# A change to a kernel

A Trainium2 kernel in raw Bass. Each change is traced through the code before it is run; then its result is given, and at the end why.

## The inputs

From the reference program:

~~~python
kernel_name = 'mk_early_fusion_embed_d1_tok_img1024_r4_f5883f'
~~~

The reference program's inputs, by name, type and shape:

~~~text
x: float32 [8, 64, 256, 4]
x_txt: int32 [8, 77]
itok_BS_0_4096: int32 [8, 77]
fside_BS_delta_x1: float32 [8, 77]
fside_BS_delta_x2: float32 [8, 77]
fside_BS_delta_y1: float32 [8, 77]
fside_BS_delta_y2: float32 [8, 77]
L0_tok_Wq_w: float32 [64, 64]
L0_tok_Wq_b: float32 [64]
L0_tok_Wk_w: float32 [64, 64]
L0_tok_Wk_b: float32 [64]
L0_tok_Wv_w: float32 [64, 64]
L0_tok_Wv_b: float32 [64]
L0_tok_w_bias: float32 [256, 256]
L0_tok_out_w: float32 [256, 256]
L0_tok_out_b: float32 [256]
L0_tok_ln_g: float32 [256]
L0_tok_ln_b: float32 [256]
L0_tok_local_mask: bool [256, 256]
L0_txt_loc_embeds: float32 [4097, 256]
L0_attn_ln1_g: float32 [2, 256]
L0_attn_ln1_b: float32 [2, 256]
L0_attn_wq: float32 [2, 256, 1024]
L0_attn_wk: float32 [2, 256, 1024]
L0_attn_wv: float32 [2, 256, 1024]
L0_attn_mem_k: float32 [2, 16, 32, 64]
L0_attn_mem_v: float32 [2, 16, 32, 64]
L0_attn_pre_proj: float32 [2, 16, 16]
L0_attn_post_proj: float32 [2, 16, 16]
L0_attn_wo: float32 [2, 1024, 256]
L0_attn_bo: float32 [2, 256]
L0_attn_ln2_g: float32 [2, 256]
L0_attn_ln2_b: float32 [2, 256]
L0_attn_w1: float32 [2, 256, 1024]
L0_attn_b1: float32 [2, 1024]
L0_attn_w2: float32 [2, 1024, 256]
L0_attn_b2: float32 [2, 256]
L0_ffn_gate_w: float32 [256, 32]
L0_ffn_shared_gate_w: float32 [256, 512]
L0_ffn_shared_up_w: float32 [256, 512]
L0_ffn_shared_down_w: float32 [512, 256]
L0_ffn_routed_gate_w: float32 [32, 256, 512]
L0_ffn_routed_up_w: float32 [32, 256, 512]
L0_ffn_routed_down_w: float32 [32, 512, 256]
~~~

## The kernel

This version passes the check below. Parts that the changes do not touch are left out, as marked.

~~~python
from contextlib import ExitStack
import numpy as np
import concourse.bass as bass
from concourse import mybir
F32 = mybir.dt.float32
I32 = mybir.dt.int32
U32 = mybir.dt.uint32
U8 = mybir.dt.uint8
ALU = mybir.AluOpType
ACT = mybir.ActivationFunctionType
AX = mybir.AxisListType
B, F, L, HD, D = 8, 64, 256, 4, 256
S_TXT = 77
SEQ = L + S_TXT
H, DH, MEM = 16, 64, 32
KEYS = SEQ + MEM
TILE0 = (0, 96, 224)
TILE_N = (96, 128, 109)
ROWS = 8
BLOCKS = -(-SEQ // ROWS)
GROUP0 = (0, 12, 28, BLOCKS)
FULL_ROWS = MEM // ROWS
EXPERTS, HID = 32, 512
SLOT_TILES = EXPERTS + (B * SEQ - EXPERTS) // 128
BIG = 3.4028234663852886e38
EPS = 1e-5
def all_rows(vector, rows):
    return bass.AP(vector.tensor, vector.offset, [[0, rows], [1, vector.shape[-1]]])
def block_width(n):
    return min(MEM + ROWS * (n + 1), KEYS)
def tile_of(n):
    return sum(n >= g for g in GROUP0[1:3])
def layer_norm_stats(dve, stats, moments, source):
    dve.bn_stats(stats, source)
    dve.drain()
    return dve.bn_aggr(moments, stats)
def tokens_stage(nc, a, c, state_h, state_x):
    with ExitStack() as ctx:
# ... lines 39 to 45 stand in the diff
        ew = sb("ew", [128, 2, L])
        mask8 = sb("mask8", [128, 2, L // 4], I32)
        maskf = sb("maskf", [128, 2, L])
        w_out = sb("w_out", [128, 2, D])
        gain = sb("gain", [128, D])
        shift = sb("shift", [128, D])
        ekv = sb("ekv", [128, 2, 2, D])
        e_q = sb("e_q", [128, 2, L])
        dq = sb("dq", [128, 2, L])
        rq = sb("rq", [128, 2, L])
        y_t = sb("y_t", [128, 2, L])
        stats = sb("stats", [128, 6])
        mom = sb("mom", [128, 2])
        rstd = sb("rstd", [128, 1])
        half = sb("half", [128, 1])
        xn = sb("xn", [128, D])
        xg = sb("xg", [128, D])
        ids = sb("ids", [S_TXT, B, 2], I32)
        idf = sb("idf", [S_TXT, B, 2])
        pad = sb("pad", [S_TXT, B, 2])
        idx = sb("idx", [S_TXT, B, 2], U32)
        fr = sb("fr", [S_TXT, 4, B])
        w4 = sb("w4", [S_TXT, 4, B])
        emb = sb("emb", [S_TXT, 2, D])
        mixed = sb("mixed", [S_TXT, D])
        p_kv = ps("p_kv", [128, 2, HD, 2, 64])
        p_q = ps("p_q", [128, 2, L])
        p_num = ps("p_num", [128, 2, L])
# ... lines 74 to 80 stand in the diff
        ek_done = sem("t_ek_done")
        eq_done = sem("t_eq_done")
        ekv_done = sem("t_ekv_done")
        nd_full = sem("t_nd_full")
        y_done = sem("t_y_done")
        h_full = sem("t_h_full")
        mom_done = sem("t_mom_done")
        rstd_done = sem("t_rstd_done")
        gathered = sem("t_gathered")
        text_done = sem("t_text_done")
        text_moved = sem("t_text_moved")
# ... lines 92 to 99 stand in the diff
                loads = [(w_q[:, :], a["Wq"]), (w_kv[:, :], a["Wkv"]), (id_b[:, :, :], a["id_b"]),
                         (ew[:, :, :], a["w_bias_t"].rearrange("(s p) t -> p s t", p=128)),
                         (mask8[:, :, :], a["mask_t"].rearrange("(s p) t -> p s t", p=128)),
                         (w_out[:, :, :], a["out_w"].rearrange("(c p) n -> p c n", p=128)),
# ... lines 104 to 118 stand in the diff
                pool.memset(half[:, :], -0.5)
                pool.drain()
                pool.wait_ge(idx_done, 1)
                for b in range(B):
                    if b:
                        pool.wait_ge(text_done, b)
                    for j in range(2):
                        pool.indirect_dma_start(emb[:, j, :], None, a["embeds"],
                                                bass.IndirectOffsetOnAxis(ap=idx[:, b, j:j + 1], axis=0)).then_inc(gathered, 16)
                    for k, n in enumerate((96, 96, 128, 128, 32)):
                        pool.wait_ge(mom_done, 5 * b + k + 1)
                        pool.tensor_scalar(rstd[0:n, :], mom[0:n, 1:2], EPS, None, ALU.add)
                        pool.drain()
                        pool.tensor_tensor(rstd[0:n, :], rstd[0:n, :], half[0:n, :], ALU.pow).then_inc(rstd_done, 1)
            @block.tensor
# ... lines 134 to 150 stand in the diff
                            for s in range(2):
# ... lines 152 to 174 stand in the diff
                dve.wait_ge(loaded, 16 * NLOAD)
                dve.tensor_copy(maskf[:, :, :], mask8[:, :, :].bitcast(U8))
                dve.tensor_copy(idf[:, :, :], ids[:, :, :]).then_inc(chain, 2)
                dve.drain()
                dve.tensor_tensor(ew[:, :, :], ew[:, :, :], maskf[:, :, :], ALU.mult).then_inc(chain, 1)
                dve.tensor_scalar(pad[:, :, :], idf[:, :, :], -1.0, 4097.0, ALU.is_equal, ALU.mult)
                dve.drain()
                dve.tensor_tensor(idx[:, :, :], idf[:, :, :], pad[:, :, :], ALU.add).then_inc(idx_done, 1)
# ... lines 183 to 188 stand in the diff
                    for s in range(2):
                        last = dve.tensor_tensor(ekv[:, s, 0, :].rearrange("p (h d) -> p h d", h=HD), p_kv[:, s, :, 1, :],
# ... lines 191 to 197 stand in the diff
                    dve.drain()
                    dve.tensor_tensor(y_t[:, :, :], p_num[:, :, :], rq[:, :, :], ALU.mult).then_inc(y_done, 1)
                    dve.wait_ge(gathered, 32 * b + 32)
                    dve.tensor_scalar(mixed[:, :], emb[:, 0, :], w4[:, 0, bass.ds(b, 1)], None, ALU.mult)
                    for k in range(1, 4):
                        dve.drain()
                        last = dve.scalar_tensor_tensor(mixed[:, :], emb[:, 1, :], w4[:, k, bass.ds(b, 1)], mixed[:, :], ALU.mult, ALU.add)
                    last.then_inc(text_done, 1)
                    k = 0
                    for g, n in enumerate((96, 128, 32)):
                        dve.drain()
                        dve.wait_ge(h_full, 3 * b + g + 1)
                        layer_norm_stats(dve, stats[0:n, :], mom[0:n, :], p_h[0:n, g, 0:D]).then_inc(mom_done, 1)
                        k += 1
                        dve.wait_ge(rstd_done, 5 * b + k)
                        dve.tensor_scalar(xn[0:n, :], p_h[0:n, g, 0:D], mom[0:n, 0:1], rstd[0:n, :], ALU.subtract, ALU.mult)
                        dve.drain()
                        dve.tensor_tensor(xg[0:n, :], xn[0:n, :], gain[0:n, :], ALU.mult)
                        dve.drain()
                        if g == 2:
                            dve.tensor_tensor(state_h[0:n, b, g, :], xg[0:n, :], shift[0:n, :], ALU.add)
                            dve.drain()
                            dve.wait_ge(text_moved, 16 * b + 16)
                            break
                        dve.tensor_tensor(state_h[0:n, b, g, :], xg[0:n, :], shift[0:n, :], ALU.add)
                        dve.drain()
                        layer_norm_stats(dve, stats[0:n, :], mom[0:n, :], state_h[0:n, b, g, :]).then_inc(mom_done, 1)
                        k += 1
                        dve.wait_ge(rstd_done, 5 * b + k)
                        dve.tensor_scalar(state_x[0:n, b, g, :], state_h[0:n, b, g, :], mom[0:n, 0:1], rstd[0:n, :],
                                          ALU.subtract, ALU.mult)
                        dve.drain()
                    n = TILE_N[2]
                    dve.tensor_scalar(xn[0:n, :], state_h[0:n, b, 2, :], 1.0, None, ALU.mult)
                    dve.drain()
                    layer_norm_stats(dve, stats[0:n, :], mom[0:n, :], xn[0:n, :])
                    dve.drain()
                    dve.tensor_copy(c["mom_last"][0:n, b, :], mom[0:n, :])
                    dve.drain().then_inc(b_done, 1)
        last_done = sem("t_last_done")
        with nc.Block() as block:
            rs = sb("rs_last", [128, B])
            mh = sb("mh_last", [128, B])
            n = TILE_N[2]
            @block.gpsimd
            def _(pool):
                pool.memset(mh[:, :], -0.5)
                pool.tensor_scalar(rs[0:n, :], c["mom_last"][0:n, :, 1], EPS, None, ALU.add)
                pool.drain()
                pool.tensor_tensor(rs[0:n, :], rs[0:n, :], mh[0:n, :], ALU.pow).then_inc(last_done, 1)
            @block.vector
            def _(dve):
                dve.wait_ge(last_done, 1)
                for b in range(B):
                    dve.tensor_scalar(state_x[0:n, b, 2, :], state_h[0:n, b, 2, :], c["mom_last"][0:n, b, 0:1], rs[0:n, b:b + 1],
                                      ALU.subtract, ALU.mult)
PAIRS = BLOCKS // 2
RING = 3
AHEAD = 3
PARTS = {"T": 2, "K": 8, "V": 2, "Q": 8, "PV": 8, "WO": 1, "T2": 2, "F1": 8, "F2": 1}
THIS, NEXT, LAST = range(3)
def body_plan():
    items = [[] for _ in range(PAIRS)]
    def pieces(kind, g, who=THIS):
        return [(kind, g, p, who) for p in range(PARTS[kind])]
    def stats(g, who, second):
# ... lines 264 to 271 stand in the diff
    items[7] += add(2, LAST, 1) + pieces("PV", 0)
    items[8] += pieces("K", 2)
    items[9] += add(0, THIS, 0) + stats(0, THIS, 1)
    items[10] += pieces("Q", 2) + pieces("T2", 0)
    items[11] += pieces("F1", 0)
    items[12] += add(0, THIS, 1)
# ... lines 278 to 288 stand in the diff
    opening = [x for x in sum(items, []) if x[3] == NEXT]
    ending = [x for x in sum(items, []) if x[3] == LAST]
    body = sum(items, [])
    def numbered(order, kinds):
        return {x: i for i, x in enumerate(x for x in order if x[0] in kinds)}
    place, place0, place9 = [numbered(x, PARTS) for x in (body, opening, ending)]
    ln_no, ln_no0, ln_no9 = [numbered(x, ("LN",)) for x in (body, opening, ending)]
    x_no, x_no9 = numbered(body, ("X",)), numbered(ending, ("X",))
    N_PIECES, N_LN, N_X = len(place), len(ln_no), len(x_no)
    PIECES0, LN0 = len(place0), len(ln_no0)
    assert N_PIECES % 2 == 0 and PIECES0 % 2 == 0 and PAIRS % RING == 0
    tails = [p for p in range(PAIRS) if block_width(2 * p) < 128 * (tile_of(2 * p) + 1)]
    with ExitStack() as ctx:
        sb = lambda n, s, d=F32: ctx.enter_context(nc.sbuf_tensor(n, s, d))
        ps = lambda n, s, d=F32: ctx.enter_context(nc.psum_tensor(n, s, d))
        sem = lambda n: ctx.enter_context(nc.semaphore(n))
        ident = c["ident"]
        wqkv = sb("wqkv", [128, 2, 3, 1024])
        wo = sb("wo", [128, 8, D])
        w1 = sb("w1", [128, 2, 1024])
        w2 = sb("w2", [128, 8, D])
        mem_v = sb("mem_v", [MEM, 1024])
        mem_k = sb("mem_k", [128, 2, 8, MEM])
        rows1 = sb("rows1", [1, 2, D])
        ones1 = sb("ones1", [1, 128])
        gb1 = sb("gb1", [128, 2, 2])
        gb2 = sb("gb2", [128, 2, 2])
        b1 = sb("b1", [128, 8])
        mixb = sb("mixb", [128, 2, 2, H])
        eye8 = sb("eye8", [128, ROWS])
        diag = sb("diag", [128, ROWS])
        mixes = sb("mixes", [128, 2, 2, H, ROWS])
        pre_mix = sb("pre_mix", [128, 128])
        post_mix = sb("post_mix", [128, 128])
        k_t = sb("k_t", [128, 8, KEYS])
        v = sb("v", [128, 3, 1024])
        q_bd = sb("q_bd", [128, 16, 8, 32])
        xn = sb("xn_a", [128, D])
        xn_t = sb("xn_t", [128, 2, MEM + 336])
        xn2_t = sb("xn2_t", [128, 2, 128])
        dots = sb("dots", [128, 2, KEYS])
        mixed = sb("mixed_a", [128, 2 * RING, KEYS])
        work = sb("work", [128, 2, KEYS])
        vals = sb("vals", [128, 2 * RING, 8, 8])
        nmax = sb("nmax", [128, 2 * RING])
        rsum = sb("rsum", [128, 2 * RING])
        rinv = sb("rinv", [128, 2 * RING])
        kept = sb("kept", [128, 2, KEYS])
        prob = sb("prob", [128, 2 * RING, 384])
        post = sb("post", [128, 2 * RING, 128])
        attn_t = sb("attn_t", [128, 4, H, 128])
        wide_t = sb("wide_t", [128, 8, 128])
        delta = sb("delta", [128, D])
        junk = sb("junk_a", [128, D])
        s1 = sb("s1", [128, 1])
        s2 = sb("s2", [128, 1])
        nmean = sb("nmean", [128, 1])
        var = sb("var", [128, 1])
        rstd = sb("rstd_a", [128, 1])
        nmr = sb("nmr", [128, 1])
        half, eps, minus, per, nper, carry_p, carry_a, carry_b, carry_v = [sb(k, [128, 1]) for k in (
            "half_a", "eps_a", "minus_a", "per_a", "nper_a", "carry_p", "carry_a", "carry_b", "carry_v")]
        zeros = sb("zeros_a", [128, 384])
        p_dots = ps("p_dots", [128, 2, 512])
        p_mix = ps("p_mix", [128, 2, 512])
        p_post = ps("p_post", [128, 2, 512])
        p_any = ps("p_any", [128, 2, 512])
        w_a, w_b, s_c, s_set, s_mixes = sem("a_weights_a"), sem("a_weights_b"), sem("a_consts"), sem("a_set"), sem("a_mixes")
        dots_full, dots_out, mix_full, mix_out, max_ready, nmax_ready, exp_ready, prob_ready, post_scaled, post_full, attn_out = [
            sem("a_" + k) for k in ("dots_full", "dots_out", "mix_full", "mix_out", "max_ready", "nmax_ready", "exp_ready",
                                    "prob_ready", "post_scaled", "post_full", "attn_out")]
        mask_ready, threshold_ready, selected, premix_ready = [
            sem("a_" + k) for k in ("mask_ready", "threshold_ready", "selected", "premix_ready")]
        piece_full, piece_out, x_added = sem("a_piece_full"), sem("a_piece_out"), sem("a_x_added")
        s1_ready, mean_ready, s2_ready, rstd_ready, xn_ready = [sem("a_" + k) for k in ("s1", "mean", "s2", "rstd", "xn")]
        NA, NB = 5, 6
        def counts(it):
            return (it * PAIRS + AHEAD, it * N_PIECES + PIECES0, it * N_LN + LN0, it * N_X + 1)
        def out_count(mode, it, x):
            if mode == "opening":
                return place0[x] + 1
            return counts(it)[1] + (place if mode == "body" else place9)[x] + 1
        def pipeline(mode, engine, start, middle, item):
# ... lines 372 to 379 left out
            else:
                for s in range(PAIRS):
                    if s:
                        start(s)
                    for x in items[s]:
# ... lines 385 to 389 left out
        def run(engine, program):
            program("opening", 0)
            with engine.Fori(0, 2 * B) as it:
# ... lines 393 to 401 left out
        with nc.Block() as block:
            @block.sync
            def _(sp):
                for dst, src in ((eye8[:, :], a["eye8"]), (diag[:, :], a["diag"]), (ones1[:, :], a["ones"][:, 0:128]),
                                 (mem_k[:, :, :, :], a["mem_k"])):
                    sp.dma_start(dst, src).then_inc(s_c, 16)
                for l in range(2):
                    for j, name in enumerate(("pre", "post")):
                        m = a[name][l]
                        src = bass.AP(m.tensor, m.offset, [[H, H], [0, ROWS], [1, H]])
                        sp.dma_start(mixb[:, l, j, :], src).then_inc(s_c, 16)
                def load_a(l):
                    for dst, src in ((wqkv[:, :, 1, :], a["wk"][l].rearrange("(c p) n -> p c n", p=128)),
# ... lines 415 to 417 left out
                        sp.dma_start(dst, src).then_inc(w_a, 16)
                def load_b(l):
                    for dst, src in ((wo[:, :, :], a["wo"][l].rearrange("(c p) n -> p c n", p=128)),
# ... lines 421 to 423 left out
                        sp.dma_start(dst, src).then_inc(w_b, 16)
                load_a(0)
                load_b(0)
                sp.wait_ge(piece_out, counts(B - 1)[1] + place[("V", 1, 1, THIS)] + 1)
                load_a(1)
                sp.wait_ge(piece_out, counts(B)[1] + place[("F2", 2, 0, LAST)] + 1)
                load_b(1)
            @block.gpsimd
            def _(pool):
# ... lines 433 to 437 left out
                for q in (nmax_ready, mask_ready, prob_ready):
                    pool.sem_inc(q, AHEAD)
                pool.sem_inc(x_added, 1)
                pool.drain().then_inc(s_set, 1)
                def program(mode, it):
# ... lines 443 to 447 left out
                    def select(p):
# ... lines 449 to 456 left out
                        for n in (2 * p, 2 * p + 1):
                            r6, w = n % (2 * RING), block_width(n)
                            pool.tensor_tensor(kept[:, n % 2, 0:w], kept[:, n % 2, 0:w], mixed[:, r6, 0:w], ALU.add)
# ... lines 460 to 465 left out
                    def start(s):
# ... lines 467 to 480 left out
                        if p >= 0:
                            pool.wait_ge(mix_out, pairs + p + 1)
                            for n in (2 * p, 2 * p + 1):
                                d0, w = MEM + ROWS * (n % BLOCKS), block_width(n % BLOCKS)
                                m = mixed[:, n % (2 * RING), d0:w]
                                pool.tensor_tensor(m, m, diag[:, 0:w - d0], ALU.add)
# ... lines 487 to 489 left out
                    def item(x):
                        kind, g, p, who = x
                        n = TILE_N[g]
                        if kind == "X":
# ... lines 494 to 496 left out
                            pool.tensor_tensor(h, h, delta[0:n, :], ALU.add)
                            pool.drain().then_inc(x_added, 1)
                        elif kind == "LN":
# ... lines 500 to 505 left out
                            pool.tensor_tensor(rstd[0:n, :], var[0:n, :], eps[0:n, :], ALU.add)
# ... lines 507 to 515 left out
            def _(pe):
                pe.sem_inc(dots_full, AHEAD)
                pe.sem_inc(mix_full, AHEAD)
                pe.sem_inc(post_full, AHEAD)
                pe.wait_ge(s_c, 16 * 8)
                pe.wait_ge(s_set, 1)
                def program(mode, it):
# ... lines 523 to 531 left out
                    def start(s):
# ... lines 533 to 544 left out
                        if mode == "opening" and p == 0:
                            out(("Q", 0, 7, NEXT))
                        if mode == "body" and p == PAIRS:
                            out(("Q", 0, 7, NEXT))
                        if mode == "body" and 2 * p in GROUP0[1:3]:
                            out(("Q", tile_of(2 * p), 7, THIS))
# ... lines 551 to 566 left out
                    def item(x):
# ... lines 568 to 571 left out
                        n, t0 = TILE_N[g], TILE0[g]
# ... lines 573 to 575 left out
                        if kind in ("T", "T2"):
                            if p == 0:
                                if who == NEXT and mode == "body":
                                    pe.wait_ge(w_a, layer_next * (16 * NA) + 16 * NA)
                                pe.wait_ge(xn_ready, lns + lno[("LN", g, 0 if kind == "T" else 1, who)] + 1)
                            last = pe.transpose(bank[:, 0:n], xn[0:n, 128 * p:128 * p + 128], ident[0:n, 0:n])
                        elif kind == "K":
                            if p == 0 and ("T", g, 1, who) in where:
                                out(("T", g, 1, who))
                            for j in range(2):
                                last = pe.matmul(bank[:, 0:n], wqkv[:, j, 1, 128 * p:128 * p + 128], xn_t[:, j, MEM + t0:MEM + t0 + n],
                                                 start=(j == 0), stop=(j == 1))
                        elif kind == "V":
# ... lines 589 to 592 left out
                            if g == 0:
                                last = pe.matmul(bank[0:m, :], ident[0:MEM, 0:128], mem_v[:, 512 * p:512 * p + 512], start=False, stop=True)
                        elif kind == "Q":
                            m = 8 * (-(-n // 8))
                            for j in range(2):
                                last = pe.matmul(bank[:, 0:m], wqkv[:, j, 0, 128 * p:128 * p + 128], xn_t[:, j, MEM + t0:MEM + t0 + m],
                                                 start=(j == 0), stop=(j == 1))
                        elif kind == "PV":
                            if p == 0 and who == LAST:
# ... lines 602 to 611 left out
                        elif kind in ("WO", "F2"):
                            if kind == "WO":
                                src, w, r = wide_t, wo, 0
                                out(("PV", g, 7, who))
                                if mode == "body" and who == THIS and g == 0:
                                    pe.wait_ge(w_b, (it // B) * (16 * NB) + 16 * NB)
                                if who == LAST:
                                    pe.wait_ge(w_b, 16 * NB)
                            else:
                                src, w, r = wide_t, w2, 1
                                out(("F1", g, 7, who))
# ... lines 623 to 625 left out
                        elif kind == "F1":
                            if p == 0:
                                out(("T2", g, 1, who))
# ... lines 629 to 634 left out
            def _(act):
                for q in (dots_out, mix_out, exp_ready, post_scaled, attn_out):
                    act.sem_inc(q, AHEAD)
                act.wait_ge(s_set, 1)
                act.wait_ge(s_mixes, 1)
                def program(mode, it):
# ... lines 641 to 691 left out
                    def item(x):
                        kind, g, p, who = x
                        n, t0 = TILE_N[g], TILE0[g]
                        rows = state_x[0:n, slot[who], g, :]
                        if kind == "MK":
# ... lines 697 to 701 left out
                        if kind == "PM":
# ... lines 703 to 728 left out
                        if kind == "T":
                            last = act.activation(xn_t[:, p, MEM + t0:MEM + t0 + n], bank[:, 0:n], ACT.Identity,
                                                  scale=gb1[:, p, 0:1], bias=gb1[:, p, 1:2])
                        elif kind == "T2":
                            last = act.activation(xn2_t[:, p, 0:n], bank[:, 0:n], ACT.Identity, scale=gb2[:, p, 0:1], bias=gb2[:, p, 1:2])
                        elif kind == "K":
                            last = act.activation(k_t[:, p, MEM + t0:MEM + t0 + n], bank[:, 0:n], ACT.Copy)
# ... lines 736 to 738 left out
                        elif kind == "Q":
# ... lines 740 to 744 left out
                        elif kind == "PV":
                            last = act.activation(wide_t[:, p, 0:n], bank[:, 0:n], ACT.Copy)
                        elif kind == "F1":
# ... lines 748 to 755 left out
            def _(dve):
                for q in (max_ready, threshold_ready):
                    dve.sem_inc(q, AHEAD)
# ... lines 759 to 789 left out
def router_stage(nc, a, c, state_h, state_x, m):
    with ExitStack() as ctx:
        sb = lambda n, s, d=F32: ctx.enter_context(nc.sbuf_tensor(n, s, d))
        ps = lambda n, s, d=F32: ctx.enter_context(nc.psum_tensor(n, s, d))
        sem = lambda n: ctx.enter_context(nc.semaphore(n))
        ident = c["ident"]
# ... lines 796 to 817 left out
        stats = sb("stats_m", [128, 6])
# ... lines 819 to 831 left out
        before = sb("before", [128, EXPERTS])
# ... lines 833 to 854 left out
        def over_tiles(engine, first, tile, following):
# ... lines 856 to 860 left out
            with engine.Fori(0, B - 1) as b:
                entry(b, False)
            entry(B - 1, True)
        with nc.Block() as block:
            @block.sync
            def _(sp):
                for dst, src in ((gate[:, :, :], a["gate_w"].rearrange("(c p) n -> p c n", p=128)),
# ... lines 868 to 871 left out
                                 (ones_r[:, :], a["ones"][:, 0:128]), (ones_c[:, :], a["ones_c"])):
                    sp.dma_start(dst, src).then_inc(loaded, 16)
                sp.wait_ge(ready, 1)
                for k in range(ZC):
                    n = SLOT_TILES // ZC
                    sp.dma_start(m["xs"][128 * n * k:128 * n * (k + 1), :].rearrange("(t p) n -> p t n", p=128),
                                 zero[:, :].unsqueeze(1).broadcast_to([128, n, D])).then_inc(zeroed, 16)
                sp.wait_ge(zeroed, 16 * ZC)
            @block.gpsimd
            def _(pool):
# ... lines 882 to 889 left out
                with pool.Fori(0, B) as b:
                    t0 = pool.snap(b * 3)
                    for g in range(3):
                        n = TILE_N[g]
                        pool.wait_ge(mom_ready, t0 + g + 1)
                        pool.tensor_tensor(rstd[0:n, :], mom[0:n, 1:2], eps[0:n, :], ALU.add)
# ... lines 896 to 906 left out
            def _(pe):
                pe.wait_ge(loaded, 16 * NL)
                pe.wait_ge(ready, 1)
                def transpose(b, g):
                    n, t = TILE_N[g], b * 3 + g
                    pe.wait_ge(xn_ready, t + 1)
                    for j in range(2):
                        last = pe.transpose(p_t[:, j, 0:n], xn[0:n, 128 * j:128 * j + 128], ident[0:n, 0:n])
# ... lines 915 to 941 left out
                pe.matmul(p_l2[0:1, 0:SLOT_TILES], e_col[0:SLOT_TILES, :],
                          ident[0:SLOT_TILES, 0:SLOT_TILES], start=True, stop=True).then_inc(row_full, 1)
# ... lines 944 to 958 left out
            def _(dve):
                dve.wait_ge(loaded, 16 * NL)
                dve.wait_ge(ready, 1)
                def normalise(b, g):
                    n, t = TILE_N[g], b * 3 + g
                    h, x = state_h[0:n, b, g, :], state_x[0:n, b, g, :]
                    dve.tensor_tensor(h, h, x, ALU.add)
                    dve.drain()
                    layer_norm_stats(dve, stats[0:n, :], mom[0:n, :], h).then_inc(mom_ready, 1)
                    dve.wait_ge(rstd_ready, t + 1)
                    dve.tensor_scalar(xn[0:n, :], h, mom[0:n, 0:1], rstd[0:n, :], ALU.subtract, ALU.mult).then_inc(xn_ready, 1)
                def tile(b, g, ahead):
# ... lines 971 to 985 left out
                    dve.tensor_scalar(d_s[0:n, :], e_s[0:n, :], 1.0, None, ALU.add)
# ... lines 987 to 995 left out
                    dve.tensor_tensor(run[:, :], run[:, :], p_c[0:1, :], ALU.add)
                    dve.drain()
                    dve.tensor_reduce(rank[0:n, bass.ds(t, 1)], junk[0:n, :], AX.X, ALU.add)
                    dve.wait_ge(y_full, t + 1)
                    dve.tensor_tensor(h, h, p_y[0:n, :], ALU.add)
                    dve.drain()
                over_tiles(dve, normalise, tile, normalise)
                dve.tensor_scalar(tiles_i[:, :], run[:, :], 127.0, None, ALU.add)
# ... lines 1004 to 1008 left out
                dve.tensor_tensor_scan(bounds[:, 0, :], ones_e[:, :], tiles_f[:, :], 0.0, ALU.mult, ALU.add)
# ... lines 1010 to 1017 left out
                dve.tensor_reduce(slot_f[:, :], spread[:, :, :], AX.X, ALU.add)
                dve.tensor_reduce(e_col[:, :], before[:, :], AX.X, ALU.add)
                dve.drain()
                dve.tensor_scalar(e_col[:, :], e_col[:, :], EXPERTS - 1.0, None, ALU.min).then_inc(col_ready, 1)
                dve.tensor_tensor(m["slot"][:, :], slot_f[:, :], rank[:, :], ALU.add).then_inc(slots_ready, 1)
                dve.wait_ge(row_full, 1)
                dve.tensor_copy(m["experts"][:, :], p_l2[0:1, 0:SLOT_TILES])
def experts_stage(nc, a, c, m):
# ... lines 1026 to 1028 left out
    with ExitStack() as ctx:
        sb = lambda n, s, d=F32: ctx.enter_context(nc.sbuf_tensor(n, s, d))
        ps = lambda n, s, d=F32: ctx.enter_context(nc.psum_tensor(n, s, d))
        sem = lambda n: ctx.enter_context(nc.semaphore(n))
        ident = c["ident"]
# ... lines 1034 to 1053 left out
        with nc.Block() as block:
            @block.sync
            def _(sp):
                def load(i, k):
                    t, u = number(i, k), k % RING
                    e = sp.value_load(m["experts"][0:1, bass.ds(t, 1)], min_val=0, max_val=EXPERTS - 1)
                    sp.dma_start(xs[:, u, :], m["xs"].rearrange("(t p) n -> t p n", p=128)[t]).then_inc(in_x[u], 16)
                    sp.dma_start(wg[:, u, :, :], a["rg"][e].rearrange("(c p) n -> p c n", p=128)).then_inc(in_w[u], 16)
                    sp.dma_start(wu[:, u, :, :], a["ru"][e].rearrange("(c p) n -> p c n", p=128)).then_inc(in_w[u], 16)
                    sp.dma_start(wd[:, u, :, :], a["rd"][e].rearrange("(c p) n -> p c n", p=128)).then_inc(in_w[u], 16)
                def store(i, k):
                    sp.wait_ge(y_out, number(i, k) + 3)
                    sp.dma_start(m["ys"].rearrange("(t p) n -> t p n", p=128)[number(i, k)], y[:, k % 2, :]).then_inc(stored[k % 2], 16)
                for k in range(RING):
                    load(0, k)
                with sp.Fori(0, LOOPS) as i:
                    for k in range(RING):
                        sp.wait_ge(y_full, number(i, k) + 1)
# ... lines 1072 to 1075 left out
                for u in range(2):
                    sp.wait_ge(stored[u], 16 * (SLOT_TILES // 2) + 16)
            @block.tensor
            def _(pe):
                def transpose(i, k):
                    u = k % RING
                    pe.wait_ge(in_x[u], round_of(i, k) * 16 + 16)
                    for j in range(2):
                        last = pe.transpose(p_t[:, 0, j, :], xs[:, u, 128 * j:128 * j + 128], ident[:, :])
# ... lines 1085 to 1109 left out
                with pe.Fori(0, LOOPS) as i:
# ... lines 1111 to 1118 left out
            def _(act):
# ... lines 1120 to 1126 left out
                with act.Fori(0, LOOPS) as i:
# ... lines 1128 to 1135 left out
            def _(dve):
                dve.sem_inc(y_out, 2)
                for u in range(2):
                    dve.sem_inc(stored[u], 16)
# ... lines 1140 to 1147 left out
                with dve.Fori(0, LOOPS) as i:
# ... lines 1149 to 1155 left out
def combine_stage(nc, out, state_h, m):
    RING = 6
    with ExitStack() as ctx:
        sem = lambda n: ctx.enter_context(nc.semaphore(n))
# ... lines 1160 to 1162 left out
        with nc.Block() as block:
# ... lines 1164 to 1172 left out
            def _(dve):
                for t, (b, g) in enumerate(tiles):
                    n = TILE_N[g]
                    dve.wait_ge(fetched[t % RING], 16 * (t // RING + 1))
                    dve.tensor_tensor(state_h[0:n, b, g, :], state_h[0:n, b, g, :], got[0:n, t % RING, :], ALU.add).then_inc(added, 1)
            @block.sync
            def _(sp):
                for t, (b, g) in enumerate(tiles):
                    sp.wait_ge(added, t + 1)
                    sp.dma_start(out[b, TILE0[g]:TILE0[g] + TILE_N[g], :], state_h[0:TILE_N[g], b, g, :]).then_inc(stored, 16)
                sp.wait_ge(stored, 16 * len(tiles))
def move_rows(nc, state_h, h_rows, back):
    with nc.semaphore("moved_in" if back else "moved_out") as moved, nc.Block() as block:
        @block.sync
        def _(sp):
            for g, n in enumerate(TILE_N):
                pair = (state_h[0:n, :, g, :], h_rows[g, 0:n])
                sp.dma_start(*(pair if back else pair[::-1])).then_inc(moved, 16)
            sp.wait_ge(moved, 48)
def build(nc, a, out):
    with ExitStack() as ctx:
        sb = lambda n, s, d=F32: ctx.enter_context(nc.sbuf_tensor(n, s, d))
        state_x = sb("state_x", [128, B + 1, 3, D])
        c = {"ident": sb("ident", [128, 128]), "mom_last": sb("mom_last", [128, B, 2])}
# ... lines 1197 to 1209 left out
def kernel(**x):
    import concourse.bacc as _bacc
    from concourse.bass_utils import run_bass_kernel_spmd as _run
    t = {k: np.asarray(v) for k, v in x.items()}
# ... lines 1214 to 1220 left out
    arrays = {
        "x": t["x"], "ids": np.stack([t["x_txt"], t["itok_BS_0_4096"]], 0).transpose(2, 1, 0),
        "fractions": np.stack([t["fside_BS_delta_" + k] for k in ("x1", "x2", "y1", "y2")], 0).transpose(2, 0, 1),
        "Wq": cat([tok("Wq_w").T, row(tok("Wq_b"))]),
        "Wkv": cat([cat([tok("Wk_w").T, row(tok("Wk_b"))]), cat([tok("Wv_w").T, row(tok("Wv_b"))])], 1),
        "id_b": cat([np.broadcast_to(eye[:64, None, :64], (64, HD, 64)), tok("out_b").reshape(1, HD, 64)]),
        "w_bias_t": tok("w_bias").T, "mask_t": np.ascontiguousarray(tok("local_mask").T).view(np.int32),
# ... lines 1228 to 1236 left out
        "ident": eye, "ones": np.ones((1, L * HD), np.float32), "ones_c": np.ones((128, 1), np.float32),
        "eye8": eye[:ROWS, :ROWS][i8],
        "diag": np.where(np.arange(ROWS)[None, :] <= i8[:, None], np.float32(0), np.float32(-BIG / 2)),
        "tri": np.triu(np.ones((128, 128), np.float32), 1),
# ... lines 1241 to 1244 left out
    arrays = {k: np.ascontiguousarray(v) for k, v in arrays.items()}
    a = {k: nc.dram_tensor("in_" + k, v.shape, mybir.dt.from_np(v.dtype), kind="ExternalInput").ap() for k, v in arrays.items()}
    out = nc.dram_tensor("out_0", (B, SEQ, D), F32, kind="ExternalOutput").ap()
    build(nc, a, out)
    r = _run(nc, [{"in_" + k: v for k, v in arrays.items()}], core_ids=[0])
    return r.results[0]["out_0"]
~~~

## The check

Each version is built for the chip and then run in the instruction-level simulator with its race detector on. The run must end, and the outputs must be finite and agree with the reference within bounds. A version can fail by a data race, a semaphore race, a deadlock, NaN or inf, wrong values, a read of memory that it has not written, or a refusal by the build. The simulator fills memory that was never written with NaN and refuses most reads of bytes that still belong to an earlier tile. The race detector takes semaphore waits and drains, with what follows from them, as order. Queue order serves between TensorE's matmuls and transposes, except in the row-tile case below; on another engine it does not order a compute instruction's write after an earlier compute instruction's read, whatever the distance. It also counts as data races, when nothing orders them, two engines on one PSUM bank and 32-partition quadrant, reads included; two matmuls from different row tiles of one tiling mode into one bank and quadrant; and two Pool instructions in which different Q7 cores both read or both write the same 16 partitions, the cores being counted from each operand's start partition. A wait on an engine's compute instruction covers its earlier compute instructions. Most reads of SBUF or PSUM bytes last written under another tensor's name are refused, padding included.

## Change 1, to the kernel above

~~~diff
--- before.py
+++ after.py
@@ -39,7 +39,7 @@
         sb = lambda n, s, d=F32: ctx.enter_context(nc.sbuf_tensor(n, s, d))
         ps = lambda n, s, d=F32: ctx.enter_context(nc.psum_tensor(n, s, d))
         sem = lambda n: ctx.enter_context(nc.semaphore(n))
-        xa = sb("xa", [65, L * HD])
+        xa = sb("xa", [65, 2, L * HD])
         w_q = sb("w_q", [65, 64])
         w_kv = sb("w_kv", [65, 128])
         id_b = sb("id_b", [65, HD, 64])
@@ -74,7 +74,7 @@
         p_den = ps("p_den", [128, 2, L])
         p_h = ps("p_h", [128, 3, 512])
         loaded = sem("t_loaded")
-        x_in = sem("t_x_in")
+        x_in = [sem("t_x_in0"), sem("t_x_in1")]
         ready = sem("t_ready")
         kv_full = sem("t_kv_full")
         q_full = sem("t_q_full")
@@ -92,8 +92,8 @@
         b_done = sem("t_b_done")
         idx_done = sem("t_idx_done")
         chain = sem("t_chain")
-        NLOAD = 12
-        xv = xa[:, :].rearrange("c (l h) -> c h l", h=HD)
+        NLOAD = 13
+        xv = [xa[:, u, :].rearrange("c (l h) -> c h l", h=HD) for u in range(2)]
         with nc.Block() as block:
             @block.sync
             def _(sp):
@@ -104,15 +104,25 @@
                          (gain[:, :], all_rows(a["ln_g"], 128)),
                          (shift[:, :], all_rows(a["ln_b"], 128)),
                          (ids[:, :, :], a["ids"]), (fr[:, :, :], a["fractions"]),
-                         (c["ident"][:, :], a["ident"]), (xa[64:65, :], a["ones"])]
+                         (c["ident"][:, :], a["ident"]), (xa[64:65, 0, :], a["ones"]), (xa[64:65, 1, :], a["ones"])]
                 assert len(loads) == NLOAD
                 for dst, src in loads:
                     sp.dma_start(dst, src).then_inc(loaded, 16)
-                with sp.Fori(0, B) as b:
-                    sp.wait_ge(b_done, b + 1)
-                    sp.dma_start(xa[0:64, :], a["x"][b].rearrange("c l h -> c (l h)")).then_inc(x_in, 16)
+                def load_x(b, u):
+                    sp.dma_start(xa[0:64, u, :], a["x"][b].rearrange("c l h -> c (l h)")).then_inc(x_in[u], 16)
+                def move_text(b):
                     sp.wait_ge(text_done, b + 1)
                     sp.dma_start(state_h[32:32 + S_TXT, b, 2, :], mixed[:, :]).then_inc(text_moved, 16)
+                for u in range(2):
+                    load_x(u, u)
+                with sp.Fori(0, B // 2 - 1) as i:
+                    for u in range(2):
+                        b = i * 2 + u
+                        move_text(b)
+                        sp.wait_ge(h_full, 3 * b + 3)
+                        load_x(i * 2 + (u + 2), u)
+                for b in (B - 2, B - 1):
+                    move_text(b)
                 sp.wait_ge(text_moved, 16 * B)
             @block.gpsimd
             def _(pool):
@@ -134,17 +144,21 @@
             def _(pe):
                 pe.wait_ge(loaded, 16 * NLOAD)
                 pe.wait_ge(ready, 1)
-                with pe.Fori(0, B) as b:
-                    pe.wait_ge(x_in, 16 * b + 16)
+                def project(i, u):
+                    x = xv[u % 2]
+                    pe.wait_ge(x_in[u % 2], 16 * (i + u // 2) + 16)
                     for s in range(2):
                         for h in range(HD):
-                            last = pe.matmul(p_kv[:, s, h, :, :], xv[:, h, s * 128:s * 128 + 128], w_kv[:, :], start=(h == 0), stop=True,
+                            last = pe.matmul(p_kv[:, s, h, :, :], x[:, h, s * 128:s * 128 + 128], w_kv[:, :], start=(h == 0), stop=True,
                                              skip_group_check=True)
                     last.then_inc(kv_full, 1)
+                    pe.wait_ge(eq_done, i * 2 + u + 1)
                     for h in range(HD):
-                        last = pe.matmul(p_q[64 * (h % 2):64 * (h % 2) + 64, h // 2, :], w_q[:, :], xv[:, h, :],
+                        last = pe.matmul(p_q[64 * (h % 2):64 * (h % 2) + 64, h // 2, :], w_q[:, :], x[:, h, :],
                                          start=(h // 2 == 0), stop=True, skip_group_check=True)
                     last.then_inc(q_full, 1)
+                def mix(i, u):
+                    b, x = i * 2 + u, xv[u]
                     pe.wait_ge(ekv_done, b + 1)
                     for out, j in ((p_num, 0), (p_den, 1)):
                         for m in range(2):
@@ -152,23 +166,34 @@
                                 last = pe.matmul(out[:, m, :], ekv[:, s, j, m * 128:m * 128 + 128], ew[:, s, :],
                                                  start=(m == 0 and s == 0), stop=(s == 1), skip_group_check=True)
                     last.then_inc(nd_full, 1)
-                    pe.wait_ge(y_done, b + 1)
+                    pe.wait_ge(y_done, b + 2)
+                    pe.wait_ge(b_done, b + 1)
                     for g, (t0, n) in enumerate(((0, 96), (96, 128), (224, 32))):
                         for m in range(2):
                             pe.matmul(p_h[0:n, g, 0:D], y_t[:, m, t0:t0 + n], w_out[:, m, :], start=(m == 0), stop=False,
                                       skip_group_check=True)
                         for h in range(HD):
-                            last = pe.matmul(p_h[0:n, g, 64 * h:64 * h + 64], xv[:, h, t0:t0 + n], id_b[:, h, :],
+                            last = pe.matmul(p_h[0:n, g, 64 * h:64 * h + 64], x[:, h, t0:t0 + n], id_b[:, h, :],
                                              start=False, stop=True, skip_group_check=True)
                         last.then_inc(h_full, 1)
+                project(0, 0)
+                with pe.Fori(0, B // 2 - 1) as i:
+                    for u in range(2):
+                        mix(i, u)
+                        project(i, u + 1)
+                mix(B // 2 - 1, 0)
+                project(B // 2 - 1, 1)
+                mix(B // 2 - 1, 1)
             @block.scalar
             def _(act):
                 act.wait_ge(chain, 3)
                 act.activation(ew[:, :, :], ew[:, :, :], ACT.Exp).then_inc(ready, 1)
+                act.sem_inc(eq_done, 1)
                 with act.Fori(0, B) as b:
                     act.wait_ge(kv_full, b + 1)
                     act.activation(ekv[:, :, 1, :].rearrange("p s (h d) -> p s h d", h=HD), p_kv[:, :, :, 0, :], ACT.Exp).then_inc(ek_done, 1)
                     act.wait_ge(q_full, b + 1)
+                    act.wait_ge(y_done, b + 1)
                     act.activation(e_q[:, :, :], p_q[:, :, :], ACT.Exp, scale=-1.0).then_inc(eq_done, 1)
             @block.vector
             def _(dve):
@@ -183,6 +208,7 @@
                 for k, (u, v) in enumerate(((1, 3), (1, 2), (0, 3), (0, 2))):
                     dve.tensor_tensor(w4[:, k, :], fr[:, u, :], fr[:, v, :], ALU.mult)
                 dve.wait_ge(ready, 1)
+                dve.sem_inc(y_done, 1)
                 dve.drain().then_inc(b_done, 1)
                 with dve.Fori(0, B) as b:
                     dve.wait_ge(ek_done, b + 1)
@@ -191,7 +217,7 @@
                                                  ekv[:, s, 1, :].rearrange("p (h d) -> p h d", h=HD), ALU.mult)
                     last.then_inc(ekv_done, 1)
                     dve.wait_ge(nd_full, b + 1)
-                    dve.wait_ge(eq_done, b + 1)
+                    dve.wait_ge(eq_done, b + 2)
                     dve.scalar_tensor_tensor(dq[:, :, :], e_q[:, :, :], 1.0, p_den[:, :, :], ALU.add, ALU.mult)
                     dve.drain()
                     dve.reciprocal(rq[:, :, :], dq[:, :, :])
@@ -264,8 +290,9 @@
         return [("LN", g, second, who), ("N", g, second, who)]
     def add(g, who, second):
         return pieces("F2" if second else "WO", g, who) + [("X", g, second, who)]
-    items[2] += pieces("Q", 1) + pieces("PV", 2, LAST)[:2]
-    items[3] += pieces("PV", 2, LAST)[2:]
+    items[1] += pieces("K", 1)
+    items[2] += pieces("Q", 1)
+    items[3] += pieces("PV", 2, LAST)
     items[4] += add(2, LAST, 0) + stats(2, LAST, 1)
     items[5] += pieces("V", 0) + pieces("T2", 2, LAST)
     items[6] += pieces("F1", 2, LAST)
@@ -278,11 +305,11 @@
     items[13] += pieces("V", 2) + stats(0, NEXT, 0)
     items[14] += pieces("V", 1) + pieces("T", 0, NEXT)
     items[15] += pieces("PV", 1)
-    items[16] += add(1, THIS, 0)
-    items[17] += [("MK", 0, 0, NEXT)] + pieces("K", 0, NEXT) + pieces("Q", 0, NEXT) + stats(1, THIS, 1)
-    items[18] += [("PM", 0, 0, NEXT)] + pieces("T2", 1) + pieces("F1", 1) + stats(1, NEXT, 0)
-    items[19] += pieces("T", 1, NEXT) + add(1, THIS, 1) + stats(2, NEXT, 0)
-    items[20] += pieces("T", 2, NEXT) + pieces("K", 1, NEXT)
+    items[16] += add(1, THIS, 0) + stats(1, THIS, 1)
+    items[17] += [("MK", 0, 0, NEXT)] + pieces("K", 0, NEXT) + pieces("Q", 0, NEXT)
+    items[18] += [("PM", 0, 0, NEXT)] + pieces("T2", 1) + stats(1, NEXT, 0)
+    items[19] += pieces("T", 1, NEXT) + pieces("F1", 1) + stats(2, NEXT, 0)
+    items[20] += add(1, THIS, 1) + pieces("T", 2, NEXT)
     return items
 def attention_stage(nc, a, c, state_x):
     items = body_plan()
~~~

### Trace

1. Hunks in order.
 - `xa` gains a slot axis `[65, 2, 1024]`, and `x_in` becomes two semaphores.
 - `NLOAD` goes to 13, with two ones-row loads and a list `xv`.
 - SP: `load_x`, `move_text`, two loads ahead, then a loop of 3 trips by 2.
 - PE: the body splits into `project` and `mix`, with waits on `eq_done`, `y_done` and `b_done`.
 - ACT: one early `eq_done` and a new wait on `y_done`. DVE: one early `y_done`, and `eq_done` at b+2.
 - `body_plan`: K of group 1 moves from NEXT in item 20 to THIS in item 1. PV 2 LAST goes wholly to item 3. Stats(1, THIS, 1) goes to 16, F1 1 to 19 and F2 1 to 20.

2. Loads and space. The list is w_q, w_kv, id_b, ew, mask8, w_out, gain, shift, ids, fr, ident and two ones rows: 13, so the assert holds. `xa` grows by 4 KiB per partition in a stage whose printed buffers come to some tens of KiB. Row 64 of both slots is written under `loaded`, rows 0-63 under `x_in[u]`, and PE waits for both.

3. Does `project` wait for the right load? Batch 0 needs x_in[0] ≥ 16 and batch 1 needs x_in[1] ≥ 16. Batch 2 is `project(0, 2)`, slot 0, 16*(0+1)+16 = 32. Batch 6 is `project(2, 2)`, 64. Batch 7 is `project(3, 1)`, 16*3+16 = 64 on slot 1. SP loads `i * 2 + (u + 2)`: 2, 3 up to 6, 7, four per slot. The counts match.

4. Can a load overwrite `xa` still being read? Slot u of batch b is last read by the identity matmuls of `mix`. `sp.wait_ge(h_full, 3 * b + 3)` waits for the third group's last matmul, which also follows `project(b)` on PE. The same wait follows PE's own `x_in` wait, so a slot semaphore never has two loads in flight.

5. Does `project(b+1)` hit PSUM in use? PE reaches it after `ekv_done` ≥ b+1. That increment follows DVE's read of `p_kv`, which itself waited for `ek_done`, after ACT's read. For `p_q`, batch b+1 waits `eq_done` ≥ b+2: one early increment plus ACT's b+1 exps, so the exp of batch b is over. The tensors fill 2+1+1+1+3 = 8 banks, none shared.

6. `e_q` has one buffer and ACT may now run ahead. ACT for batch b waits `y_done` ≥ b+1, that is the early one plus b products. The product of batch b-1 follows the drain after the `dq` read. At b=0 the early increment suffices, at b=7 the value needed is 8. DVE waits `eq_done` ≥ b+2, the exp of its own batch.

7. `ekv`: ACT's write for b+1 follows `kv_full` b+2, raised by matmuls issued after the `p_num`/`p_den` matmuls of b and after PE's `ekv_done` wait. Thus both PE's and DVE's reads have finished. DVE's write of half 0 follows that ACT write through `ek_done`.

8. `p_num` and `p_den` of batch b+1 follow `ekv_done` b+2, which DVE raises after the previous product. For `p_h`, `b_done` ≥ b+1 means the initial drain plus b finished batches. `y_t` of b+1 is written after DVE has seen h_full 3b+3.

9. Could the early increments be confused with real ones? ACT's first `eq_done` exp needs `q_full`, which needs the early one on PE. DVE's first `y_done` product needs `eq_done` ≥ 2, which ACT raises only after `y_done` ≥ 1. Each wait has one way of being met.

10. Deadlock by hand at b=0: PE projects, ACT makes the exps, DVE makes ekv, PE mixes, DVE makes y (y_done 2) and then text. SP moves text, PE fills `p_h` with b_done at 1, then projects batch 1. DVE finishes with the move done; SP's `h_full` wait comes after the move and needs only PE. The tail runs mix 6, project 7, mix 7. SP ends with moves 6 and 7. No cycle appears.

11. Plan counts. Opening pieces: T 2, K 8, Q 8, T 2, T 2 = 22, even. The body stays at 120. The LN order and the X order are unchanged.

12. K1 THIS: its guard `("T", g, 1, who) in where` is now false, since T1 is NEXT. Is the `xn_t` write covered? K1's first piece is place 0 of the body, preceded by T2's two NEXT pieces, with T1's before those. Two banks of `p_any` mean a piece needs the one two before it evacuated. That is T2's first, after T1's on ACT's queue. The bank wait stands in left-out lines, but Q1 already depended on that ordering. Weights: T0 NEXT waits `w_a`, and `load_a(1)` waits for V1 THIS, after K1.

13. `k_t` columns 128-255: pairs 0 to 5 reach at most width 128, so none needs K1. At p=6 PE waits for Q1's last piece (item 2), which counts after K1 (item 1). The old dots of pairs 6-20 precede K1 on PE, so ACT's overwrite follows them through K1's piece.

14. `xn_a`: N(1, THIS, 1) at 16 follows T0 NEXT's evacuation. T2 1 reads it at 18 before N(1, NEXT, 0), T1 at 19 before N(2, NEXT, 0), and T2 NEXT reads at 20. `add` followed by `stats` in one item already occurs in items 4 and 9.

15. `xn2_t`: T2 1 at 18, F1 at 19, next written at item 5. `wide_t`: PV1 15, WO 16, F1 19, F2 20, then PV LAST 3, WO 4. `delta` keeps the X order. PV LAST in item 3 still precedes V0 in item 5. The wait inside PV for LAST is left out, but a later place only makes its events older. Group 0's attention runs through these steps, as it did at item 2.

16. Weighing: no fault was met on the printed lines. The riskiest new access is K1's read of `xn_t` without its own T wait, closed by the bank rotation of T2's pieces. Next is ACT's `e_q` rewrite, closed by `act.wait_ge(y_done, b + 1)`. The forecast is that the version passes, with the remaining doubt in the left-out pipeline lines.

Verdict before the run: it passes the check (chance of passing: 85 in 100).

### Result

The version passed the check.

## Why change 1 passed

A near version deadlocked:

~~~text
DeadlockException: Deadlock detected!
simulate(): machine quiescent with 19 timeline(s) still parked — deadlock:
  Core 0: ACT waits for PE, PE waits for ACT.
  The program has branches, so an instruction said to be still to come may never run.
  Core 0: ACT is stuck at I-3411 (Activation, kernel.py:764): a_piece_full (Sem142) is 22 and must be >= 39. PE I-1763 (Matmult, kernel.py:615) would add 1, but comes 1 instruction after I-1762, where PE is stuck; 155 more instructions would add to it.
  Core 0: 
~~~

From that version to this one:

~~~diff
--- before.py
+++ after.py
@@ -292,6 +292,4 @@
         return pieces("F2" if second else "WO", g, who) + [("X", g, second, who)]
     items[1] += pieces("K", 1)
-    items[1] += pieces("K", 1)
-    items[1] += pieces("K", 1)
     items[2] += pieces("Q", 1)
     items[3] += pieces("PV", 2, LAST)
@@ -312,5 +310,5 @@
     items[18] += [("PM", 0, 0, NEXT)] + pieces("T2", 1) + stats(1, NEXT, 0)
     items[19] += pieces("T", 1, NEXT) + pieces("F1", 1) + stats(2, NEXT, 0)
-    items[20] += pieces("T", 2, NEXT) + add(1, THIS, 1)
+    items[20] += add(1, THIS, 1) + pieces("T", 2, NEXT)
     return items
 def attention_stage(nc, a, c, state_x):
~~~

The change adds `items[1] += pieces("K", 1)`, and the pass depends on that key list standing once in the body. The deciding rule is in the code: `numbered` builds a dict keyed by the piece, and waits use `place[x]`. A repeated key keeps only its last index, while `len(place)` counts distinct keys.

With one copy, the 120 body pieces are numbered 0 to 119 and `N_PIECES` is 120. K1's first piece is place 0, so after the 22 opening pieces the ACT side waits for 22 + 0 + 1 = 23, which PE's next piece supplies.

The near version listed K1 three times. Its first piece then carried index 16, although it was the first piece issued. The message shows exactly this: `a_piece_full (Sem142) is 22 and must be >= 39`, and 22 + 16 + 1 = 39. PE is parked one instruction before the matmul that would add 1, and the message has it waiting for ACT. Likely that is the bank wait, computed from the same inflated index; its lines are left out.

The `N_PIECES` assert would not have caught this, since 120 distinct keys is still even. The order in item 20 also differs, but the opening takes only its T pieces, alike in both versions, and the stop comes at the first body piece, before the body reaches item 20.

On a chip. No chip run of this version is shown, and a pass in the simulator leaves that open.

The trace in hindsight. No step's conclusion proved false, but one remark in step 12 does not hold: before the change Q1 came after K1 NEXT, whose guard `out(("T", g, 1, who))` waits for T1, so Q1 did not rest on the bank rotation. Step 11 decided it: its body of 120, 40 per group for three groups, matches the pieces issued only because each key is listed once; the 22 opening pieces hold in both versions. The step did not say that `numbered` keeps the last index of a repeated key, which is the hazard that the near run exposes. Step 12's "place 0 of the body" is borne out by the near message, since 39 − 22 − 1 = 16 is two extra sets of eight.

Step 12's bank wait and step 15's wait inside PV rested on left-out lines. The pass settles both for the simulator; step 10's hand-run order is borne out too.

To carry over. When work items are moved in a plan whose semaphore counts come from a dict keyed by item, check that every key occurs once in the body. A repeat shifts the waits to its last index, while a parity assert on the dict's length still holds.
